# A change to a kernel

A Trainium2 kernel in raw Bass. Each change is traced through the code before it is run; then its result is given, and at the end why.

## The inputs

From the reference program:

~~~python
kernel_name = 'mk_vit_tower_cls_d2_tok_img1024_r4_d2a70d'
~~~

The reference program's inputs, by name, type and shape:

~~~text
x: float32 [32, 3, 84, 84]
cls_tok: float32 [1, 1, 256]
L0_tok_W: float32 [768, 256]
L0_attn_Wq: float32 [256, 256]
L0_attn_bq: float32 [256]
L0_attn_Wk: float32 [256, 256]
L0_attn_bk: float32 [256]
L0_attn_Wv: float32 [256, 256]
L0_attn_bv: float32 [256]
L0_attn_Wo: float32 [256, 256]
L0_attn_bo: float32 [256]
L0_ffn_ln_scale: float32 [256]
L0_ffn_ln_bias: float32 [256]
L0_ffn_attn_w: float32 [256, 256]
L0_ffn_attn_b: float32 [256]
L0_ffn_gate_w: float32 [8, 256]
L0_ffn_w1: float32 [8, 256, 1024]
L0_ffn_b1: float32 [8, 1024]
L0_ffn_w2: float32 [8, 1024, 256]
L0_ffn_b2: float32 [8, 256]
L0_ffn_next_w: float32 [256, 256]
L0_ffn_next_b: float32 [256]
L1_attn_mask: int32 [4, 512]
L1_attn_Wq: float32 [256, 256]
L1_attn_bq: float32 [256]
L1_attn_Wk: float32 [256, 256]
L1_attn_bk: float32 [256]
L1_attn_Wv: float32 [256, 256]
L1_attn_bv: float32 [256]
L1_attn_Wo: float32 [256, 256]
L1_attn_bo: float32 [256]
L1_ffn_gate_w: float32 [256, 32]
L1_ffn_shared_gate_w: float32 [256, 512]
L1_ffn_shared_up_w: float32 [256, 512]
L1_ffn_shared_down_w: float32 [512, 256]
L1_ffn_routed_gate_w: float32 [32, 256, 512]
L1_ffn_routed_up_w: float32 [32, 256, 512]
L1_ffn_routed_down_w: float32 [32, 512, 256]
~~~

## The kernel

This version passes the check below. Parts that the changes do not touch are left out, as marked.

~~~python
from contextlib import ExitStack
import numpy as np
import concourse.bass as bass
from concourse import mybir
F32 = mybir.dt.float32
BF16 = mybir.dt.bfloat16
I32 = mybir.dt.int32
ALU = mybir.AluOpType
ACT = mybir.ActivationFunctionType
AX = mybir.AxisListType
IMAGES, POSITIONS, D = 32, 26, 256
TOKENS = IMAGES * POSITIONS
GROUPS = 8
GT = TOKENS // GROUPS
GI = IMAGES // GROUPS
DC = D // 128
# ... lines 17 to 21 left out
EXPERTS = 32
HEADS, HD = 16, 16
# ... lines 24 to 28 left out
STRIP = 32
LANES = 128 // STRIP
MAX_STRIPS = (TOKENS - EXPERTS) // STRIP + EXPERTS
MAX_QUADS = -(-MAX_STRIPS // LANES)
STILL = 7
WINDOW_PARTS = (0, 1, 3)
BLOCKS = MAX_QUADS + 2
SORTED = BLOCKS * 128
SLOTS = 8
# ... lines 38 to 44 stand in the diff
SHARED_AT = ((), (), (), (2,), (3, 4), (5, 6, 7), (), ())
ROUND = float(2 ** 23)
XROW = D + 1
# ... lines 48 to 54 stand in the diff
QUAD = LANES + 1
NTABLE = T_QUAD + 16 * QUAD
T_MORE, T_FEEDS = NTABLE, NTABLE + 1
BASE = SLOTS * SLOT
# ... lines 59 to 72 stand in the diff
          ident_in, masks_in, tri_in, route_in, out):
    sorted_x = nc.dram_tensor("sorted_x", (SORTED, XROW), F32, kind="Internal").ap()
    with ExitStack() as ctx:
        def sb(name, shape, dt=F32):
            return ctx.enter_context(nc.sbuf_tensor(name, shape, dt))
        def sem(name):
            return ctx.enter_context(nc.semaphore(name))
        arena = sb("arena", [128, ARENA])
        at = [4 * 4096]
        def carve(n):
            at[0] += n
            return arena[:, at[0] - n:at[0]]
        ring = arena[:, 0:4 * 4096].rearrange("p (s n) -> p s n", s=4)
        feeds_s = arena[:, 0:BASE]
# ... lines 87 to 104 left out
        bcol_s = carve(NBCOL)
        bo1_s = carve(D)
        ident = sb("ident", [128, 128])
        masks = carve(256 + 2 * GT)
        tri = sb("tri", [GT, 3 * GT + 128], BF16)
# ... lines 110 to 118 left out
        route = quad[:, 3840:3840 + NROUTE]
        q1, kE, kO = qT, kT, xA
        vrow = sb("vrow", [128, GROUPS, XROW])
        xw = vrow
# ... lines 123 to 134 left out
        flat7 = rows7[:, :, :].rearrange("p a d -> p (a d)")
        big = flat7[0:GT, 1024:1280].rearrange("p (g e) -> p g e", e=EXPERTS)
# ... lines 137 to 148 left out
        valT = flat5[:, HALF:HALF + DC * GT].rearrange("p (c t) -> p c t", c=DC)
# ... lines 150 to 156 stand in the diff
        own = sb("own", [128, 32 + MAX_QUADS])
        target = sb("target", [128, SPILLS + 1], I32)
        live = sb("live", [128, 2, SPILLS])
# ... lines 160 to 182 stand in the diff
        def gcol(g):
            return slice(g * GT, (g + 1) * GT)
# ... lines 185 to 192 left out
        def lagged(steps, stages):
            for t in range(steps):
                for stage, lag in stages:
                    if 0 <= t - lag < GROUPS:
                        stage(t - lag)
        def more_quads(engine):
            return engine.value_load(table[0:1, T_MORE:T_MORE + 1], min_val=1, max_val=MAX_QUADS - STILL)
        def weights_of(engine, q):
            at = q * QUAD + T_QUAD
# ... lines 202 to 208 stand in the diff
            return lanes[:, PLACE[u], 0:THIRD]
        def up_of(u):
            return lanes[:, PLACE[u], THIRD:2 * THIRD]
        def down_of(u, parity):
            return odd_down[u] if parity else lanes[:, PLACE[u], 2 * THIRD:LANE]
        block = ctx.enter_context(nc.Block())
        @block.sync
        def _(sp):
            sp.dma_start(tokw_s[:, :, :], tokw).then_inc(s["tokw_in"], 16)
            for i in range(4):
                sp.dma_start(pat[:, 2 * i:2 * i + 2, :], patches[:, 2 * i:2 * i + 2, :]).then_inc(pat_in[i], 16)
# ... lines 220 to 231 left out
            sp.dma_start(w1o_s[:, :, :], w1o).then_inc(s["w1_in"], 16)
            for e in range(2, 4):
                sp.dma_start(ring[:, e, :], experts0[e]).then_inc(ring_in[e], 16)
            sp.dma_start(gate_s[:, :, :], gate).then_inc(s["gate_in"], 16)
            sp.dma_start(shared_s[:, :], shared).then_inc(s["shared_in"], 16)
            sp.dma_start(tri[:, :], tri_in).then_inc(s["tri_in"], 16)
            sp.wait_ge(s["tail_zero"], 1)
            sp.dma_start(sorted_x.rearrange("(r p) c -> p r c", p=128),
                         zrow.unsqueeze(1).to_broadcast([128, BLOCKS, XROW])).then_inc(s["blank_in"], 16)
            sp.dma_start(out[TOKENS:, :].rearrange("(r p) c -> p r c", p=128),
                         zrow[:, 0:D].unsqueeze(1).to_broadcast([128, SPILLS, D])).then_inc(s["blank_in"], 16)
# ... lines 243 to 263 stand in the diff
                                                                              skip_runtime_bounds_check_because=IN_TABLE)
                e = nc.s_assert_within(e, 0, EXPERTS - 1, skip_runtime_bounds_check_because=IN_TABLE)
                return e, at, nc.s_assert_within(free, 1, MAX_QUADS + 1)
            def feed(of, lane):
                e, at, free = of
                sp.wait_ge(s["copied_dve"], free)
                sp.wait_ge(s["copied_act"], free)
                sp.dma_start(feeds_s[:, bass.ds(at, SLOT)], experts1[bass.ds(e, 1)].rearrange("e p n -> (e p) n")).then_inc(lane_in[lane], 16)
# ... lines 272 to 293 stand in the diff
            def rows(b, lhs, rhs, chunks, col=0):
                for c in range(chunks):
                    a = lhs(c)
                    last = mm(P[b][0:a.shape[1], col:col + D], a, rhs(c), start=(c == 0), stop=(c == chunks - 1))
                return last
            def tok(g):
                if g % 2 == 0:
                    pe.wait_ge(pat_in[g // 2], 16)
# ... lines 302 to 392 left out
            def down(g):
# ... lines 394 to 401 left out
                last.then_inc(s["down_done"], 1)
# ... lines 403 to 405 left out
            def den(g):
                pe.wait_ge(s["qz_ready"], g + 1)
                if g == 0:
                    pe.wait_ge(s["nx_sum"], GROUPS)
# ... lines 410 to 415 stand in the diff
                last.then_inc(s["den_done"], 1)
# ... lines 417 to 579 left out
            pe.wait_ge(s["table_ready"], 1)
            def window_here(q):
                if q in WINDOW_PARTS:
                    pe.wait_ge(windows_in[WINDOW_PARTS.index(q)], 16)
                if q == STILL:
                    pe.wait_ge(l_window_in, 16)
                    pe.wait_ge(s["l_added"], 16)
            def next_xt(q):
                window_here(q)
# ... lines 589 to 594 stand in the diff
                pe.wait_ge(s["gatew_in"], 2 * (q + 1))
                if q >= 1:
                    pe.wait_ge(s["sgate_ready"], q)
                strips(0, gate_of).then_inc(s["gate_done"], 1)
# ... lines 599 to 601 left out
                strips(2, up_of).then_inc(s["up1_done"], 1)
# ... lines 603 to 606 left out
                if q >= 1:
# ... lines 608 to 611 left out
                        pe.wait_ge(s["y_ready"], q - 1)
# ... lines 613 to 622 stand in the diff
                    pe.wait_ge(s[n], i + (STILL + 2))
                pe.wait_ge(s["l_y_ready"], i + 1)
                down_strips(STILL % 2).then_inc(s["l_dn_done"], 1)
# ... lines 626 to 631 stand in the diff
        @block.scalar
        def _(act):
            A = nc.scalar.activation
# ... lines 635 to 641 left out
            act.wait_ge(s["bias_in"], 16)
# ... lines 643 to 709 left out
            def spread_evac(g):
# ... lines 711 to 713 left out
                A(spr, P[5][:, 32:32 + DC * GT].rearrange("p (c t) -> p c t", c=DC), ACT.Copy).then_inc(s["spr_ready"], 1)
            def relu_scores(g):
# ... lines 716 to 720 left out
                for r in range(2, 4):
# ... lines 722 to 727 stand in the diff
            def scale_rows(first, end):
                for g in range(first, end):
                    A(x3[0:GT, g, :], x3[0:GT, g, :], ACT.Copy, scale=lgm[:, GROUPS + g:GROUPS + g + 1]).then_inc(s["xs_scaled"], 1)
            nc.scalar.nop().then_inc(s["copied_act"], 1)
            def copy_third(where, n, to):
                return A(to, third(where, n), ACT.Copy)
            for n in range(2 * IC):
                if n == 2 * IC - 2:
                    act.wait_ge(s["table_ready"], 1)
                    need, where = weights_of(act, 0)
                    act.wait_ge(s["loaded"], need)
# ... lines 739 to 742 left out
                if n == 1:
                    act.wait_ge(s["topv_ready"], 1)
                    A(lgm[:, GROUPS:2 * GROUPS], lgm[:, 0:GROUPS], ACT.Sigmoid).then_inc(s["score_ready"], 1)
                    act.wait_ge(s["score_ready"], 1)
# ... lines 747 to 752 left out
                A(zB[:, n % 2, :], bank(n % 2, HALF), ACT.Silu).then_inc(s["silu0_done"], 1)
            def xT_evac():
                return A(xT, bank(4, DC, 128), ACT.Copy)
            def hT_evac():
# ... lines 757 to 762 stand in the diff
            need, where = weights_of(act, 1)
            for q in range(STILL + 1):
# ... lines 765 to 768 left out
                if q < STILL:
                    act.wait_ge(s["loaded"], need)
                    copy_third(where[2], 0, gate_of(2))
                    copy_third(where[3], 0, gate_of(3)).then_inc(s["gatew_in"], 1)
                    act.wait_ge(s["xt_done"] if q + 1 < STILL else s["l_xt_done"], q + 2 if q + 1 < STILL else 1)
                    act.wait_ge(s["up1_done"], q + 1)
                    xT_evac().then_inc(s["xT_ready"], 1)
                    copy_third(where[2], 1, up_of(2)).then_inc(s["upw_in"], 1)
                if q >= 1:
                    act.wait_ge(s["dn_done"], q)
                if q < STILL:
                    copy_third(where[2], 2, down_of(2, (q + 1) % 2)).then_inc(s["copied_act"], 1)
                    act.wait_ge(s["ht_done"], q + 1)
# ... lines 782 to 799 stand in the diff
                silu_gate().then_inc(s["l_sgate_ready"], 1)
        @block.vector
        def _(dve):
            V = nc.vector
            chain = [0]
            def link(ins):
                chain[0] += 1
                ins.then_inc(s["vec"], 1)
                dve.wait_ge(s["vec"], chain[0])
# ... lines 809 to 913 left out
            def scan1(g):
# ... lines 915 to 921 left out
                V.tensor_tensor(qz[:, :, :], qz[:, :, :], q1[:, :, gcol(g)], ALU.mult).then_inc(s["qz_ready"], 1)
# ... lines 923 to 929 left out
            lagged(GROUPS + 2, [(nx_evac, 2), (xa_evac, 1), (h2_norm, 2), (h1_norms, 0), (but_last(z_evac), 3), (but_last(v_evac), 3), (attention_front, 1),
                                (eo_evac, 1), (h2_bias, 2)])
            def inverse(g):
# ... lines 933 to 938 stand in the diff
            def val_norm(g):
# ... lines 940 to 943 left out
                V.tensor_tensor(valT, bank(4, DC, GT), spr, ALU.mult).then_inc(s["val_ready"], 1)
            def mask_scores(g):
# ... lines 946 to 954 left out
            def h3_moments(g):
                dve.wait_ge(s["wo1_done"], g + 1)
                dve.wait_ge(s["h_biased"], g + 1)
                V.tensor_tensor(h[:, g, :], h[:, g, :], P[6][0:GT, 0:D], ALU.add).then_inc(s["h0_ready"], 1)
                dve.wait_ge(s["h0_ready"], 2 * GROUPS + g + 1)
                moments(h[:, g, :])
            def x3_scale(g):
                normalise(h[:, g, :], x3[0:GT, g, :], "x3_ready")
            def last_group(g):
# ... lines 964 to 967 left out
            def features(g):
# ... lines 969 to 979 stand in the diff
            dve.wait_ge(s["topv_ready"], 1)
            link(V.tensor_tensor(big[:, :, :], logits, per_group(0), ALU.is_equal))
# ... lines 982 to 989 stand in the diff
                dve.wait_ge(s["silu0_done"], n + 1)
                V.tensor_tensor(hidT[:, m, half * HALF:(half + 1) * HALF], zB[:, n % 2, :], bank(2 + n % 2, HALF), ALU.mult)\
                    .then_inc(s["hid_ready"], 1)
# ... lines 993 to 1064 stand in the diff
            V.tensor_copy(table[:, T_QUAD:NTABLE], P[4][0:1, 256:256 + 16 * QUAD]).then_inc(s["table_ready"], 1)
            def mul():
                return V.tensor_tensor(hw, sg, P[2][:, :], ALU.mult)
            def y_evac(to):
                return V.tensor_copy(to, P[3][:, 0:D])
            def copy_gate(where):
                V.tensor_copy(gate_of(0), third(where[0], 0))
                return V.tensor_copy(gate_of(1), third(where[1], 0))
            def copy_up(where):
                V.tensor_copy(up_of(0), third(where[0], 1))
                V.tensor_copy(up_of(1), third(where[1], 1))
                return V.tensor_copy(up_of(3), third(where[3], 1))
# ... lines 1077 to 1080 left out
            def shared_rows(g):
                dve.wait_ge(s["sd_done"], g + 1)
                V.tensor_tensor(h[:, g, :], h[:, g, :], P[6 + g % 2][0:GT, 0:D], ALU.add).then_inc(s["h_final"], 1)
            def aim_static():
                for part in windows_in:
# ... lines 1086 to 1097 stand in the diff
            copy_gate(where).then_inc(s["gatew_in"], 1)
            hidden(5)
            copy_up(where).then_inc(s["upw_in"], 1)
# ... lines 1101 to 1106 left out
            for q in range(STILL + 1):
# ... lines 1108 to 1115 left out
                if q < STILL:
                    dve.wait_ge(s["loaded"], need)
                    copy_gate(where).then_inc(s["gatew_in"], 1)
                    copy_up(where).then_inc(s["upw_in"], 1)
# ... lines 1120 to 1124 left out
                if q >= 1:
                    dve.wait_ge(s["dn_done"], q)
                    y_evac(xw[:, q - 1, 0:D]).then_inc(s["y_ready"], 1)
                if q < STILL:
# ... lines 1129 to 1147 stand in the diff
                dve.wait_ge(s["l_aimed"], i + 1)
                V.scalar_tensor_tensor(target[:, SPILLS:], live[:, 1, STILL:], live[:, 0, STILL:], route[:, C_SPILL + STILL:C_SPILL + SPILLS],
                                       ALU.mult, ALU.add).then_inc(s["l_aim_ready"], 1)
# ... lines 1151 to 1157 stand in the diff
        def _(pool):
            nc.gpsimd.memset(zrow, 0.0).then_inc(s["tail_zero"], 1)
# ... lines 1160 to 1167 left out
            pool.wait_ge(s["slot_ready"], 1)
            pool.wait_ge(s["blank_in"], 32)
            for g in range(GROUPS):
                pool.wait_ge(s["xs_scaled"], g + 1)
# ... lines 1172 to 1180 stand in the diff
                    .then_inc(done, 16)
            pool.dma_start(xw[:, STILL, 0:128], sorted_x[STILL * 128:(STILL + 1) * 128, 0:128]).then_inc(l_window_in, 16)
            pool.dma_start(xw[:, STILL, 128:], sorted_x[STILL * 128:(STILL + 1) * 128, 128:]).then_inc(s["l_added"], 16)
            for g in range(GROUPS):
# ... lines 1185 to 1211 stand in the diff
    import numpy as _np
# ... lines 1213 to 1221 left out
    pt = _np.concatenate([_np.zeros((32, 1, 768), pt.dtype), pt], axis=1)
    pt = pt.reshape(GROUPS, GT, FC, 128).transpose(3, 0, 2, 1).reshape(128, GROUPS, FC * GT)
    cls = _np.zeros((GI, POSITIONS, D), _np.float32)
    cls[:, 0] = a["cls_tok"].reshape(1, D)
# ... lines 1226 to 1242 stand in the diff
    tri[:, :GT] = t[:, None] < t[None]
# ... lines 1244 to 1256 stand in the diff
    def experts(gw, uw, dw):
        n = gw.shape[0]
        parts = [w.reshape(n, -1, 128, w.shape[-1]).transpose(0, 2, 1, 3).reshape(n, 128, -1) for w in (gw, uw, dw) if w is not None]
        return _np.concatenate(parts, axis=2)
    feeds = {
# ... lines 1262 to 1282 left out
    inverse = _np.argsort(order)
    return got[inverse]
~~~

## The check

Each version is built for the chip and then run in the instruction-level simulator with its race detector on. The run must end, and the outputs must be finite and agree with the reference within bounds. A version can fail by a data race, a semaphore race, a deadlock, NaN or inf, wrong values, a read of memory that it has not written, or a refusal by the build. The simulator fills memory that was never written with NaN and refuses most reads of bytes that still belong to an earlier tile.

## Change 1, to the kernel above

~~~diff
--- before.py
+++ after.py
@@ -38,7 +38,9 @@
 TURNS = EXPERTS // SLOTS
 THIRD = DC * INNER
 SLOT = 2 * DC * INNER + IC * D
-FEEDS = (EXPERTS - SLOTS - 1) // 2
+EARLY = 6
+LOOK = 4
+FEEDS = (EXPERTS - 2) // 2
 SPILLS = STILL + 1
 ROWS_FIRST = 5
 SHARED_FIRST = 2
@@ -48,7 +50,7 @@
 IN_TABLE = "VectorE bounds each entry when it makes the table"
 BQ0, BK0, LNS, LNB, AB, BQ1, BK1, B2, B1 = 0, 2, 4, 6, 8, 10, 12, 14, 30
 EVEN, ODD = B1 + GROUPS * HC, B1 + GROUPS * HC + 1
-NBCOL = ODD + 1
+C_IOTA = ODD + 1
 BV0, BO0, NXB, BV1, BO1 = range(5)
 FEED = 3
 T_QUAD = FEED * EXPERTS
@@ -59,14 +61,13 @@
 LANE = 3 * THIRD
 HOLD = BASE + LANES * LANE
 ARENA = HOLD + IC * TOKENS + SLOT
-C_IOTA = 0
 C_K = C_IOTA + EXPERTS
 C_QUAD = C_K + 1
 C_RING = C_QUAD + MAX_QUADS
 C_FEED = C_RING + TURNS
-C_POS = C_FEED + FEEDS
-C_ID = C_POS + 1
-C_SPILL = C_ID + GROUPS
+C_ID = C_FEED + FEEDS
+NBCOL = C_ID + GROUPS
+C_SPILL = 0
 C_SPILL1 = C_SPILL + SPILLS
 NROUTE = C_SPILL1 + SPILLS
 def tower(nc, patches, cls, tokw, w0, wx, w1a, w1o, gate, shared, experts0, experts1, bcol, brow,
@@ -150,7 +151,14 @@
         onehot_b = sb("onehot_b", [GT, GROUPS, EXPERTS], BF16)
         lgm = carve(6 * GROUPS)[0:GT, :]
         slot_i = sb("slot_i", [GT, GROUPS], I32)
-        rt = carve(8 * EXPERTS).rearrange("p (a e) -> p a e", a=8)
+        ranks = flat7[:, 0:640].rearrange("p (a e) -> p a e", a=10)
+        chosen, visits, load, ends, scratch64, zeros64 = (ranks[:, i, :] for i in range(6))
+        strips_of, raw = ranks[:, 6, 0:EXPERTS], ranks[:, 6, EXPERTS:]
+        others, seen = ranks[:, 7, 0:EXPERTS], ranks[:, 7, EXPERTS:]
+        seen_rank, scratch32 = ranks[:, 8, 0:EXPERTS], ranks[:, 8, EXPERTS:]
+        first_lg, first_max = ranks[0:GT, 9, 0:EXPERTS], ranks[0:GT, 9, EXPERTS:EXPERTS + 1]
+        first_of = scratch32
+        early_at = sb("early_at", [1, EARLY], I32)
         table = sb("table", [1, NTABLE + 2], I32)
         tcol = sb("tcol", [128, 5])
         tfl = sb("tfl", [1, MAX_QUADS + FEEDS + 2])
@@ -160,23 +168,25 @@
         idb = vrow[0:GT, :, D:XROW]
         rexp = x2[:, 1, :]
         P = [ctx.enter_context(nc.psum_tensor(f"P{i}", [128, 512], F32)) for i in range(8)]
-        names = ("consts ident_in cls_in pat_in tokw_in w0_in wx_in w1_in gate_in shared_in bias_in brow_in route_in tri_in "
+        names = ("consts ident_in cls_in tokw_in w0_in wx_in w1_in gate_in shared_in bias_in brow_in route_in tri_in "
                  "zeroed tail_zero vpad_zero vec var_ready rstd_ready "
                  "tok_done h0_ready trA_done xA_ready "
                  "qk0_done z0_sum z0_ready exp0_done qk0_ready v0_done v0_ready att_done att_ready oT_done oT_ready "
                  "wo_done n_ready wo_read tr1_done nT_ready n2T_ready xa_done xaT_ready up_done gelu_done down_done eoT_ready "
                  "nx_done nx_sum nx_gelu x2_ready tr2_done x2T_ready qk1_done z1_ready v1_done v1_ready h_biased "
                  "m1_ready exp1_done q1_ready z_scan qz_ready den_done den_read rden_ready rexp_ready spread_done spr_ready k1_ready sc_done sc_ready relu_ready av_done val_ready wo1_done x3_ready tr3_done x3T_ready lg_done "
-                 "onehot_ready prefix_done score_ready topv_ready slot_ready feeds_ready feeds_done feeds_table blocks_ready table_done table_ready xs_scaled "
+                 "look onehot_ready prefix_done score_ready topv_ready slot_ready feeds_ready feeds_done feeds_table blocks_ready table_done table_ready xs_scaled "
                  "sg_done silu0_done hid_ready sd_done h_final blank_in "
                  "loaded copied_dve copied_act gatew_in upw_in xt_done xT_ready gate_done up1_done sgate_ready hw_ready ht_done hT_ready dn_done y_ready "
                  "l_xt_done l_xT_ready l_gate_done l_up_done l_sgate_ready l_hw_ready l_ht_done l_hT_ready l_dn_done l_y_ready "
-                 "aim_ready l_aimed l_aim_ready l_added l_gatew_in l_target_ready l_turn stored").split()
+                 "aim_ready l_aimed l_aim_ready l_added l_gatew_in l_upw_in l_target_ready l_turn stored").split()
         s = {n: sem(n) for n in names}
         ring_in = [sem(f"ring_in{i}") for i in range(4)]
         lane_in = [sem(f"lane_in{i}") for i in range(2)]
+        early_in = [sem(f"early_in{i}") for i in range(EARLY // 2)]
         windows_in = [sem(f"windows_in{i}") for i in range(len(WINDOW_PARTS))]
         l_window_in = sem("l_window_in")
+        l_rows_in = sem("l_rows_in")
         added = sem("added")
         pat_in = [sem(f"pat_in{i}") for i in range(4)]
         xs_sent = sem("xs_sent")
@@ -202,7 +212,7 @@
             row = table[0:1, at:at + QUAD] if isinstance(q, int) else table[0:1, bass.ds(at, QUAD)]
             _, found = nc.values_load_multi_w_load_instructions(row, engines=[engine.engine], min_val=0, max_val=(SLOTS - 1) * SLOT,
                                                                 skip_runtime_bounds_check_because=IN_TABLE)
-            return nc.s_assert_within(found[LANES], 1, EXPERTS + 1), found[0:LANES]
+            return nc.s_assert_within(found[LANES], 1, EXPERTS + EARLY), found[0:LANES]
         def third(where, n):
             return feeds_s[:, bass.ds(where + n * THIRD, THIRD)]
         def gate_of(u):
@@ -243,21 +253,20 @@
             for e in range(4, GROUPS):
                 sp.wait_ge(s["down_done"], e - 3)
                 sp.dma_start(ring[:, e - 4, :], experts0[e]).then_inc(ring_in[e - 4], 16)
-            def early(e):
-                sp.dma_start(feeds_s[:, e * SLOT:(e + 1) * SLOT], experts1[e]).then_inc(lane_in[e % 2], 16)
-            for e, group in ((0, 5), (1, 6), (2, 7), (3, 7), (4, 8), (5, 8)):
-                sp.wait_ge(s["down_done"], group)
-                early(e)
+            sp.wait_ge(s["down_done"], GROUPS)
             sp.wait_ge(s["nx_sum"], GROUPS)
             sp.wait_ge(s["v1_ready"], GROUPS)
-            early(6)
-            early(7)
+            sp.wait_ge(s["look"], 3)
+            _, first_experts = nc.values_load_multi_w_load_instructions(early_at[:, :], engines=[sp.engine], min_val=0, max_val=EXPERTS - 1,
+                                                                        skip_runtime_bounds_check_because=IN_TABLE)
+            for k in range(EARLY):
+                sp.dma_start(feeds_s[:, k * SLOT:(k + 1) * SLOT], experts1[bass.ds(first_experts[k], 1)].rearrange("e p n -> (e p) n"))\
+                    .then_inc(early_in[k // 2], 16)
             sp.wait_ge(s["sc_done"], GROUPS)
             sp.dma_start(route[:, :], route_in).then_inc(s["route_in"], 16)
-            for lane in range(2):
-                sp.wait_ge(lane_in[lane], 16 * SLOTS // 2)
-            nc.sync.nop().then_inc(s["loaded"], 1)
-            sp.wait_ge(s["feeds_table"], 1)
+            for k in range(EARLY // 2):
+                sp.wait_ge(early_in[k], 32)
+                nc.sync.nop().then_inc(s["loaded"], 2)
             def entry(n):
                 row = table[0:1, FEED * n:FEED * (n + 1)] if isinstance(n, int) else table[0:1, bass.ds(n * FEED, FEED)]
                 _, (e, at, free) = nc.values_load_multi_w_load_instructions(row, engines=[sp.engine], min_val=0, max_val=(SLOTS - 1) * SLOT,
@@ -272,22 +281,28 @@
             def window(i):
                 q, end = (WINDOW_PARTS + (STILL,))[i:i + 2]
                 sp.dma_start(xw[:, q:end, :], sorted_x[q * 128:end * 128, :].rearrange("(r p) c -> p r c", p=128)).then_inc(windows_in[i], 16)
-            feed(entry(0), 0)
-            second = entry(1)
-            feed(second, 1)
             sp.wait_ge(xs_sent, 16 * GROUPS)
             for i in range(len(WINDOW_PARTS)):
                 window(i)
+            sp.wait_ge(s["feeds_table"], 1)
+            feed(entry(0), 0)
+            feed(entry(1), 1)
             feeds = sp.value_load(table[0:1, T_FEEDS:T_FEEDS + 1], min_val=1, max_val=FEEDS)
             with sp.Fori(0, feeds) as r:
                 for j in range(2):
                     of = entry(r * 2 + (j + 2))
-                    sp.wait_ge(lane_in[j], 16 * (r + (SLOTS // 2 + 1)))
+                    sp.wait_ge(lane_in[j], 16 * (r + 1))
                     nc.sync.nop().then_inc(s["loaded"], 1)
                     feed(of, j)
             for j in range(2):
-                sp.wait_ge(lane_in[j], 16 * (feeds + (SLOTS // 2 + 1)))
+                sp.wait_ge(lane_in[j], 16 * (feeds + 1))
                 nc.sync.nop().then_inc(s["loaded"], 1)
+            sp.wait_ge(s["table_ready"], 1)
+            more = more_quads(sp)
+            with sp.Fori(0, more) as i:
+                sp.wait_ge(s["l_xt_done"], i + 1)
+                sp.wait_ge(s["l_aim_ready"], i + 1)
+                sp.dma_start(xw[:, STILL, :], sorted_x[bass.ds(i * 128 + (STILL + 1) * 128, 128), :]).then_inc(l_rows_in, 16)
         @block.tensor
         def _(pe):
             mm = nc.tensor.matmul
@@ -410,6 +425,12 @@
                     pe.wait_ge(s["eoT_ready"], GROUPS)
                 if g >= 1:
                     pe.wait_ge(s["spr_ready"], g)
+                if g == LOOK + 1:
+                    pe.wait_ge(s["look"], 1)
+                    mm(P[5][:, 256:256 + EXPERTS], tri[:, GT:GT + 128], onehot_b[:, 0, :], start=True, stop=True)
+                if g == LOOK + 2:
+                    pe.wait_ge(s["look"], 2)
+                    mm(P[5][0:1, 288:288 + EARLY], tcol[0:EXPERTS, 2:3], ident[0:EXPERTS, 0:EARLY], start=True, stop=True)
                 for c in range(DC):
                     last = mm(P[5][0:GT, c * HEADS // DC:(c + 1) * HEADS // DC], qz[:, c, :],
                               masks[:, bass.ds(128 + 2 * GT, HEADS // DC, HD)], start=True, stop=True)
@@ -589,6 +610,7 @@
                 if q >= 1:
                     pe.wait_ge(s["xT_ready"], q)
                 xt(q).then_inc(s["xt_done" if q < STILL else "l_xt_done"], 1)
+            more = more_quads(pe)
             next_xt(0)
             for q in range(STILL + 1):
                 pe.wait_ge(s["xT_ready"], q + 1)
@@ -613,10 +635,9 @@
                     down_strips((q - 1) % 2).then_inc(s["dn_done"], 1)
                 pe.wait_ge(s["hw_ready"], q + 1)
                 ht().then_inc(s["ht_done" if q < STILL else "l_ht_done"], 1)
-            more = more_quads(pe)
             pe.wait_ge(s["y_ready"], STILL)
             with pe.Fori(0, more) as i:
-                pe.wait_ge(l_window_in, 16 * (i + 2))
+                pe.wait_ge(l_rows_in, 16 * (i + 1))
                 xt(STILL).then_inc(s["l_xt_done"], 1)
                 pe.wait_ge(s["l_hT_ready"], i + 1)
                 for n in ("copied_dve", "copied_act"):
@@ -626,6 +647,7 @@
                 pe.wait_ge(s["l_xT_ready"], i + 1)
                 pe.wait_ge(s["l_gatew_in"], 2 * (i + 1))
                 strips(0, gate_of).then_inc(s["l_gate_done"], 1)
+                pe.wait_ge(s["l_upw_in"], 2 * (i + 1))
                 strips(2, up_of).then_inc(s["l_up_done"], 1)
                 pe.wait_ge(s["l_hw_ready"], i + 1)
                 ht().then_inc(s["l_ht_done"], 1)
@@ -722,6 +744,8 @@
                     A(S[0:GT, g % 2, r * 4 * GT:(r + 1) * 4 * GT], P[r][0:GT, 0:4 * GT], ACT.Relu).then_inc(s["relu_ready"], 1)
             def x3_evac(g):
                 act.wait_ge(s["tr3_done"], g + 1)
+                if g == LOOK - 3:
+                    A(first_lg, P[7][0:GT, DC * GT:DC * GT + EXPERTS], ACT.Copy)
                 A(x3T[:, :, gcol(g)], bank(7, DC, GT), ACT.Copy).then_inc(s["x3T_ready"], 1)
             lagged(GROUPS + 3, [(spread_evac, 1), (lambda g: g > 1 and k_evac(g), 0), (x3_evac, 3),
                                 (lambda g: 0 < g < GROUPS - 1 and exp1(g + 1), 0), (relu_scores, 0), (expand, 0)])
@@ -757,6 +781,7 @@
                 return A(hT, P[1][:, :], ACT.Copy)
             def silu_gate():
                 return A(sg, P[0][:, :], ACT.Silu)
+            more = more_quads(act)
             act.wait_ge(s["xt_done"], 1)
             xT_evac().then_inc(s["xT_ready"], 1)
             copy_third(where[2], 2, down_of(2, 0)).then_inc(s["copied_act"], 1)
@@ -782,18 +807,16 @@
                     hT_evac().then_inc(s["hT_ready"], 1)
                     if q + 2 <= STILL:
                         need, where = weights_of(act, q + 2)
-            act.wait_ge(s["up1_done"], STILL + 1)
-            more = more_quads(act)
             with act.Fori(0, more) as i:
                 need, where = weights_of(act, i + (STILL + 1))
                 act.wait_ge(s["l_ht_done"], i + 1)
                 hT_evac().then_inc(s["l_hT_ready"], 1)
                 act.wait_ge(s["loaded"], need)
                 copy_third(where[2], 0, gate_of(2))
-                copy_third(where[3], 0, gate_of(3))
+                copy_third(where[3], 0, gate_of(3)).then_inc(s["l_gatew_in"], 1)
                 act.wait_ge(s["l_xt_done"], i + 2)
                 xT_evac().then_inc(s["l_xT_ready"], 1)
-                copy_third(where[2], 1, up_of(2)).then_inc(s["l_gatew_in"], 1)
+                copy_third(where[2], 1, up_of(2)).then_inc(s["l_upw_in"], 1)
                 act.wait_ge(s["l_dn_done"], i + 1)
                 copy_third(where[2], 2, down_of(2, STILL % 2)).then_inc(s["copied_act"], 1)
                 act.wait_ge(s["l_gate_done"], i + 1)
@@ -933,6 +956,10 @@
                 dve.wait_ge(s["den_done"], g + 1)
                 if g >= 1:
                     dve.wait_ge(s["rexp_ready"], g)
+                if g == LOOK + 1:
+                    V.tensor_scalar(seen, P[5][:, 256:256 + EXPERTS], 0.0, None, ALU.is_gt)
+                if g == LOOK + 2:
+                    V.tensor_copy(early_at[:, :], P[5][0:1, 288:288 + EARLY]).then_inc(s["look"], 1)
                 V.tensor_scalar_add(rden, P[5][0:GT, 0:HEADS], 1e-6).then_inc(s["den_read"], 1)
                 dve.wait_ge(s["den_read"], g + 1)
                 V.reciprocal(rden, rden).then_inc(s["rden_ready"], 1)
@@ -969,11 +996,25 @@
                 if g > 1:
                     elu1(g)
                     scan1(g)
-            lagged(GROUPS + 2, [(features, 0), (val_norm, 1), (h3_moments, 2), (inverse, 0), (mask_scores, 0), (x3_scale, 2), (last_group, 0)])
+            at_k = bcol_s[:, C_K:C_K + 1]
+            def first_look(g):
+                if g == LOOK:
+                    dve.wait_ge(s["x3T_ready"], LOOK - 2)
+                    V.memset(zeros64, 0.0)
+                    link(V.tensor_reduce(first_max, first_lg, AX.X, ALU.max))
+                    V.tensor_scalar(onehot_b[:, 0, :], first_lg, first_max, None, ALU.is_ge).then_inc(s["look"], 1)
+                if g == LOOK + 1:
+                    link(V.tensor_tensor_scan(seen_rank, seen, zeros64[:, 0:EXPERTS], 0.0, ALU.add, ALU.add))
+                    link(V.tensor_scalar(scratch32, seen_rank, at_k, None, ALU.is_le))
+                    link(V.tensor_reduce(own[:, 0:1], scratch32, AX.X, ALU.add))
+                    V.tensor_scalar_min(tcol[:, 2:3], own[:, 0:1], float(EXPERTS - 1)).then_inc(s["look"], 1)
+                if g == LOOK + 2:
+                    link(V.scalar_tensor_tensor(chosen[:, 0:EXPERTS], seen_rank, float(EARLY), seen, ALU.is_le, ALU.mult))
+                    V.tensor_scalar(others, chosen[:, 0:EXPERTS], 0.0, None, ALU.is_equal)
+            lagged(GROUPS + 2, [(features, 0), (val_norm, 1), (h3_moments, 2), (inverse, 0), (first_look, 0), (mask_scores, 0), (x3_scale, 2), (last_group, 0)])
             logits = P[7][0:GT, DC * GT:DC * GT + 256].rearrange("p (g e) -> p g e", e=EXPERTS)
-            iota = route[0:GT, C_IOTA:C_IOTA + EXPERTS].unsqueeze(1).to_broadcast([GT, GROUPS, EXPERTS])
+            iota = bcol_s[0:GT, C_IOTA:C_IOTA + EXPERTS].unsqueeze(1).to_broadcast([GT, GROUPS, EXPERTS])
             dve.wait_ge(s["lg_done"], GROUPS)
-            dve.wait_ge(s["route_in"], 16)
             def per_group(col):
                 return lgm[:, col * GROUPS:(col + 1) * GROUPS].unsqueeze(2).to_broadcast([GT, GROUPS, EXPERTS])
             V.tensor_reduce(lgm[:, 0:GROUPS], logits, AX.X, ALU.max).then_inc(s["topv_ready"], 1)
@@ -982,8 +1023,7 @@
             link(V.tensor_tensor(big[:, :, :], big[:, :, :], iota, ALU.mult))
             link(V.tensor_reduce(lgm[:, 2 * GROUPS:3 * GROUPS], big[:, :, :], AX.X, ALU.min))
             V.tensor_tensor(onehot_b[:, :, :], iota, per_group(2), ALU.is_equal).then_inc(s["onehot_ready"], 1)
-            V.tensor_copy(idb[:, :, 0], route[0:GT, C_ID:C_ID + GROUPS])
-            V.memset(rt[:, 7, :], 0.0)
+            V.tensor_copy(idb[:, :, 0], bcol_s[0:GT, C_ID:C_ID + GROUPS])
             nc.vector.nop().then_inc(s["copied_dve"], 1)
             def hidden(n):
                 m, half = n // 2, n % 2
@@ -993,72 +1033,64 @@
             hidden(0)
             dve.wait_ge(s["onehot_ready"], 1)
             dve.wait_ge(s["prefix_done"], 1)
-            count = rt[:, 6, :]
             rank, first, slot = (lgm[:, i * GROUPS:(i + 1) * GROUPS] for i in (3, 4, 5))
-            link(V.tensor_copy(count, P[5][:, 256:256 + EXPERTS]))
-            V.tensor_scalar(rt[:, 5, :], count, 1.0 / STRIP, (STRIP - 1) / (2.0 * STRIP), ALU.mult, ALU.add)
+            two = "p (a e) -> p a e"
+            V.tensor_scalar(raw, P[5][:, 256:256 + EXPERTS], 1.0 / STRIP, (STRIP - 1) / (2.0 * STRIP), ALU.mult, ALU.add)
+            V.scalar_tensor_tensor(chosen[:, EXPERTS:], P[5][:, 256:256 + EXPERTS], 0.0, others, ALU.is_gt, ALU.mult)
             link(V.tensor_tensor(big[:, :, :], P[4][0:GT, 0:256].rearrange("p (g e) -> p g e", e=EXPERTS), onehot_b[:, :, :], ALU.mult))
-            V.tensor_scalar(rt[:, 2, :], rt[:, 5, :], ROUND, ROUND, ALU.add, ALU.subtract)
-            link(V.tensor_reduce(rank, big[:, :, :], AX.X, ALU.add))
-            link(V.tensor_tensor_scan(rt[:, 3, :], rt[:, 2, :], rt[:, 7, :], 0.0, ALU.add, ALU.add))
-            link(V.tensor_tensor(rt[:, 4, :], rt[:, 3, :], rt[:, 2, :], ALU.subtract))
-            link(V.tensor_tensor(big[:, :, :], onehot_b[:, :, :], rt[0:GT, 4, :].unsqueeze(1).to_broadcast([GT, GROUPS, EXPERTS]), ALU.mult))
+            link(V.tensor_scalar(strips_of, raw, ROUND, ROUND, ALU.add, ALU.subtract))
+            V.tensor_reduce(rank, big[:, :, :], AX.X, ALU.add)
+            link(V.tensor_tensor(load.rearrange(two, a=2), chosen.rearrange(two, a=2),
+                                 strips_of.unsqueeze(1).to_broadcast([128, 2, EXPERTS]), ALU.mult))
+            link(V.tensor_tensor_scan(ends, load, zeros64, 0.0, ALU.add, ALU.add))
+            link(V.tensor_tensor(scratch64, ends, load, ALU.subtract))
+            link(V.tensor_tensor(scratch64, scratch64, chosen, ALU.mult))
+            link(V.tensor_tensor(first_of, scratch64[:, 0:EXPERTS], scratch64[:, EXPERTS:], ALU.add))
+            link(V.tensor_tensor(big[:, :, :], onehot_b[:, :, :], first_of[0:GT, :].unsqueeze(1).to_broadcast([GT, GROUPS, EXPERTS]), ALU.mult))
             link(V.tensor_reduce(first, big[:, :, :], AX.X, ALU.add))
             link(V.scalar_tensor_tensor(slot, first, float(STRIP), rank, ALU.mult, ALU.add))
             V.tensor_copy(slot_i[:, :], slot).then_inc(s["slot_ready"], 1)
             hidden(1)
-            at_k = route[:, C_K:C_K + 1]
-            used, visits, hits = rt[:, 0, :], rt[:, 1, :], rt[:, 1, SLOTS - 1:SLOTS]
-            place, scratch8 = own[:, 8:8 + SLOTS], own[:, 8 + SLOTS:8 + 2 * SLOTS]
-            ids8 = own[:, 8 + 2 * SLOTS:8 + 3 * SLOTS]
-            V.tensor_scalar_add(ids8, route[:, C_IOTA:C_IOTA + SLOTS], 64.0)
-            link(V.tensor_scalar(used, count, 0.0, None, ALU.is_gt))
-            link(V.tensor_tensor_scan(visits, used, rt[:, 7, :], 0.0, ALU.add, ALU.add))
-            V.tensor_tensor(rt[:, 4, :], visits, used, ALU.subtract)
-            V.tensor_tensor(own[:, 1:2], at_k, hits, ALU.add)
-            link(V.scalar_tensor_tensor(place, visits[:, 0:SLOTS], 2.0, ids8, ALU.mult, ALU.subtract))
-            link(V.tensor_scalar(place, place, hits, float(SLOTS - 1), ALU.subtract, ALU.add))
-            V.tensor_scalar(rt[:, 5, :], visits, own[:, 1:2], None, ALU.is_le)
-            link(V.tensor_tensor(place, place, used[:, 0:SLOTS], ALU.mult))
-            link(V.tensor_tensor(scratch8, ids8, visits[:, 0:SLOTS], ALU.subtract))
-            V.tensor_reduce(own[:, 2:3], rt[:, 5, :], AX.X, ALU.add)
-            link(V.tensor_tensor(place, place, scratch8, ALU.add))
-            V.tensor_scalar_add(own[:, 1:2], own[:, 1:2], float(-SLOTS))
-            link(V.scalar_tensor_tensor(scratch8, place, route[:, C_POS:C_POS + 1], ids8, ALU.is_equal, ALU.mult))
+            hits, total = visits[:, EXPERTS - 1:EXPERTS], visits[:, 2 * EXPERTS - 1:2 * EXPERTS]
+            turns = own[:, 4:4 + TURNS]
+            def in_ring(rank_col, to):
+                link(V.tensor_scalar(turns, bcol_s[:, C_RING:C_RING + TURNS], rank_col, None, ALU.is_le))
+                link(V.tensor_reduce(own[:, 2:3], turns, AX.X, ALU.add))
+                link(V.scalar_tensor_tensor(own[:, 3:4], own[:, 2:3], float(-SLOTS), rank_col, ALU.mult, ALU.add))
+                return V.tensor_scalar(to, own[:, 3:4], float(SLOT), None, ALU.mult)
+            link(V.tensor_tensor_scan(visits, chosen, zeros64, 0.0, ALU.add, ALU.add))
+            V.tensor_tensor(scratch64, visits, chosen, ALU.subtract)
+            link(V.tensor_tensor(own[:, 0:1], at_k, hits, ALU.add))
+            V.tensor_scalar(scratch32, visits[:, EXPERTS:], own[:, 0:1], None, ALU.is_le)
+            link(V.tensor_scalar_add(own[:, 1:2], own[:, 0:1], float(-SLOTS)))
+            link(V.scalar_tensor_tensor(scratch64, scratch64, own[:, 1:2], load, ALU.is_le, ALU.mult))
+            V.tensor_reduce(own[:, 2:3], scratch32, AX.X, ALU.add)
+            link(V.tensor_reduce(own[:, 1:2], scratch64, AX.X, ALU.add))
+            quads = own[:, 32:32 + MAX_QUADS]
             V.tensor_scalar_min(tcol[:, 2:3], own[:, 2:3], float(EXPERTS - 1))
-            link(V.tensor_reduce(own[:, 3:4], scratch8, AX.X, ALU.add))
-            link(V.scalar_tensor_tensor(rt[:, 4, :], rt[:, 4, :], own[:, 1:2], rt[:, 2, :], ALU.is_le, ALU.mult))
-            V.tensor_scalar(tcol[:, 3:4], own[:, 3:4], float(SLOT), None, ALU.mult)
-            link(V.tensor_reduce(own[:, 1:2], rt[:, 4, :], AX.X, ALU.add))
-            quads = own[:, 32:32 + MAX_QUADS]
-            link(V.tensor_scalar(quads, route[:, C_QUAD:C_QUAD + MAX_QUADS], own[:, 1:2], None, ALU.is_lt))
-            link(V.tensor_reduce(own[:, 0:1], quads, AX.X, ALU.add))
-            V.tensor_scalar_add(tcol[:, 4:5], own[:, 0:1], 1.0).then_inc(s["feeds_ready"], 1)
+            link(V.tensor_scalar(quads, bcol_s[:, C_QUAD:C_QUAD + MAX_QUADS], own[:, 1:2], None, ALU.is_lt))
+            in_ring(own[:, 0:1], tcol[:, 3:4])
+            link(V.tensor_reduce(own[:, 1:2], quads, AX.X, ALU.add))
+            V.tensor_scalar_add(tcol[:, 4:5], own[:, 1:2], 1.0).then_inc(s["feeds_ready"], 1)
             hidden(2)
             some, rounds = tfl[:, 0:FEEDS], tfl[:, FEEDS:FEEDS + 1]
-            link(V.tensor_scalar(some, route[0:1, C_FEED:C_FEED + FEEDS], rt[0:1, 1, SLOTS - 1:SLOTS], None, ALU.add))
-            link(V.tensor_scalar(some, some, rt[0:1, 1, EXPERTS - 1:EXPERTS], None, ALU.is_lt))
+            link(V.tensor_scalar(some, bcol_s[0:1, C_FEED:C_FEED + FEEDS], visits[0:1, EXPERTS - 1:EXPERTS], None, ALU.add))
+            link(V.tensor_scalar(some, some, visits[0:1, 2 * EXPERTS - 1:2 * EXPERTS], None, ALU.is_lt))
             link(V.tensor_reduce(rounds, some, AX.X, ALU.add))
             V.tensor_scalar(table[:, T_FEEDS:T_FEEDS + 1], rounds, 1.0, None, ALU.max)
-            link(V.scalar_tensor_tensor(rt[:, 5, :], rt[:, 3, :], at_k, used, ALU.is_le, ALU.mult))
-            V.tensor_scalar_add(own[:, 1:2], visits[:, EXPERTS - 1:EXPERTS], -1.0)
+            link(V.scalar_tensor_tensor(scratch64, ends, at_k, chosen, ALU.is_le, ALU.mult))
+            V.tensor_scalar_add(own[:, 1:2], total, -1.0)
             dve.wait_ge(s["feeds_done"], 1)
             V.tensor_copy(table[:, 0:T_QUAD], P[5][0:1, 288:288 + T_QUAD]).then_inc(s["feeds_table"], 1)
             hidden(3)
-            link(V.tensor_reduce(own[:, 0:1], rt[:, 5, :], AX.X, ALU.add))
-            link(V.scalar_tensor_tensor(own[:, 0:1], own[:, 0:1], own[:, 1:2], hits, ALU.min, ALU.subtract))
-            V.tensor_scalar(tcol[:, 1:2], own[:, 0:1], 2.0, 1.0, ALU.add, ALU.max)
-            link(V.tensor_scalar_add(own[:, 0:1], own[:, 0:1], float(SLOTS)))
-            turns = own[:, 4:4 + TURNS]
-            link(V.tensor_scalar(turns, route[:, C_RING:C_RING + TURNS], own[:, 0:1], None, ALU.is_le))
-            link(V.tensor_reduce(own[:, 2:3], turns, AX.X, ALU.add))
-            link(V.scalar_tensor_tensor(own[:, 0:1], own[:, 2:3], float(-SLOTS), own[:, 0:1], ALU.mult, ALU.add))
-            link(V.scalar_tensor_tensor(scratch8, place, own[:, 0:1], ids8, ALU.is_equal, ALU.mult))
-            link(V.tensor_reduce(own[:, 3:4], scratch8, AX.X, ALU.add))
-            V.tensor_scalar(tcol[:, 0:1], own[:, 3:4], float(SLOT), None, ALU.mult).then_inc(s["blocks_ready"], 1)
+            link(V.tensor_reduce(own[:, 0:1], scratch64, AX.X, ALU.add))
+            link(V.tensor_scalar(own[:, 0:1], own[:, 0:1], own[:, 1:2], None, ALU.min))
+            link(V.tensor_scalar(own[:, 1:2], own[:, 0:1], hits, None, ALU.subtract))
+            V.tensor_scalar_add(tcol[:, 1:2], own[:, 1:2], float(EARLY + 1))
+            in_ring(own[:, 0:1], tcol[:, 0:1]).then_inc(s["blocks_ready"], 1)
             hidden(4)
             all_quads, loops = tfl[:, FEEDS + 1:FEEDS + 1 + MAX_QUADS], tfl[:, FEEDS + 1 + MAX_QUADS:]
-            link(V.tensor_scalar(all_quads, route[0:1, C_QUAD:C_QUAD + MAX_QUADS], rt[0:1, 3, EXPERTS - 1:EXPERTS], None, ALU.is_lt))
+            link(V.tensor_scalar(all_quads, bcol_s[0:1, C_QUAD:C_QUAD + MAX_QUADS], ends[0:1, 2 * EXPERTS - 1:2 * EXPERTS], None, ALU.is_lt))
             link(V.tensor_reduce(loops, all_quads, AX.X, ALU.add))
             V.tensor_scalar(table[:, T_MORE:T_MORE + 1], loops, float(-STILL), 1.0, ALU.add, ALU.max)
             dve.wait_ge(s["table_done"], 1)
@@ -1086,12 +1118,14 @@
                     dve.wait_ge(part, 16)
                 dve.wait_ge(l_window_in, 16)
                 dve.wait_ge(s["l_added"], 16)
+                dve.wait_ge(s["route_in"], 16)
                 ids8 = xw[:, 0:SPILLS, D]
                 V.tensor_scalar(live[:, 0, :], ids8, 0.0, None, ALU.is_gt)
                 link(V.tensor_tensor(live[:, 1, :], ids8, route[:, C_SPILL1:C_SPILL1 + SPILLS], ALU.subtract))
                 link(V.tensor_tensor(live[:, 1, :], live[:, 1, :], live[:, 0, :], ALU.mult))
                 V.tensor_tensor(target[:, 0:SPILLS], live[:, 1, :], route[:, C_SPILL:C_SPILL + SPILLS], ALU.add).then_inc(s["aim_ready"], 1)
             dve.wait_ge(s["table_ready"], 1)
+            more = more_quads(dve)
             need, where = weights_of(dve, 0)
             dve.wait_ge(s["loaded"], need)
             dve.wait_ge(s["xs_scaled"], GROUPS)
@@ -1129,19 +1163,19 @@
                     copy_down(where, (q + 1) % 2).then_inc(s["copied_dve"], 1)
                     if q + 2 <= STILL:
                         need, where = weights_of(dve, q + 2)
-            more = more_quads(dve)
+            nc.vector.nop().then_inc(s["l_aim_ready"], 1)
             nc.vector.nop().then_inc(s["l_y_ready"], 1)
             nc.vector.nop().then_inc(s["l_turn"], 1)
             nc.vector.nop().then_inc(s["l_target_ready"], 1)
             with dve.Fori(0, more) as i:
                 need, where = weights_of(dve, i + (STILL + 1))
                 dve.wait_ge(s["loaded"], need)
-                copy_gate(where)
-                copy_up(where).then_inc(s["l_gatew_in"], 1)
+                copy_gate(where).then_inc(s["l_gatew_in"], 1)
                 dve.wait_ge(s["l_dn_done"], i + 1)
                 y_evac(y_last).then_inc(s["l_y_ready"], 1)
+                copy_up(where).then_inc(s["l_upw_in"], 1)
                 copy_down(where, STILL % 2).then_inc(s["copied_dve"], 1)
-                dve.wait_ge(l_window_in, 16 * (i + 2))
+                dve.wait_ge(l_rows_in, 16 * (i + 1))
                 ids = xw[:, STILL, D:XROW]
                 V.tensor_scalar(live[:, 0, STILL:], ids, 0.0, None, ALU.is_gt)
                 V.tensor_tensor(live[:, 1, STILL:], ids, route[:, C_SPILL1 + STILL:C_SPILL1 + SPILLS], ALU.subtract).then_inc(s["l_aimed"], 1)
@@ -1151,7 +1185,7 @@
                 dve.wait_ge(s["l_sgate_ready"], i + 1)
                 dve.wait_ge(s["l_up_done"], i + 1)
                 mul().then_inc(s["l_hw_ready"], 1)
-                dve.wait_ge(s["l_aim_ready"], i + 1)
+                dve.wait_ge(s["l_aim_ready"], i + 2)
                 dve.wait_ge(s["l_added"], 16 * (i + 2))
                 V.tensor_copy(target[:, STILL:SPILLS], target[:, SPILLS:]).then_inc(s["l_target_ready"], 1)
         @block.gpsimd
@@ -1172,9 +1206,6 @@
                 pool.indirect_dma_start(sorted_x, bass.IndirectOffsetOnAxis(ap=slot_i[:, g:g + 1], axis=0), vrow[0:GT, g, :], None)\
                     .then_inc(xs_sent, 16)
             pool.wait_ge(xs_sent, 16 * GROUPS)
-            def window(r):
-                rows_r = slice(r * 128, (r + 1) * 128) if isinstance(r, int) else bass.ds(r * 128, 128)
-                pool.dma_start(xw[:, STILL, :], sorted_x[rows_r, :]).then_inc(l_window_in, 16)
             def add_rows(c, done):
                 y = xw[:, c, 0:D] if c < STILL else y_last
                 pool.indirect_dma_start(out, bass.IndirectOffsetOnAxis(ap=target[:, c:c + 1], axis=0), y, None, compute_op=ALU.add)\
@@ -1185,27 +1216,20 @@
                 pool.wait_ge(s["h_final"], g + 1)
                 pool.dma_start(out[gcol(g), :], h[:, g, :]).then_inc(s["stored"], 16)
             pool.wait_ge(s["table_ready"], 1)
+            more = more_quads(pool)
             for r in range(STILL):
                 if r == 0:
                     pool.wait_ge(s["aim_ready"], 1)
                     pool.wait_ge(s["stored"], 16 * GROUPS)
-                if r == STILL - 1:
-                    pool.wait_ge(s["l_xt_done"], 1)
-                    window(STILL + 1)
                 pool.wait_ge(s["y_ready"], r + 1)
                 add_rows(r, added)
-            more = more_quads(pool)
             with pool.Fori(0, more) as i:
                 pool.wait_ge(s["l_turn"], i + 1)
                 pool.wait_ge(s["l_target_ready"], i + 1)
                 pool.wait_ge(s["l_y_ready"], i + 2)
                 nc.gpsimd.tensor_tensor(rstd[0:1, :], mhalf[0:1, :], mhalf[0:1, :], ALU.subtract).then_inc(s["l_turn"], 1)
                 add_rows(STILL, s["l_added"])
-                pool.wait_ge(s["l_xt_done"], i + 2)
-                pool.wait_ge(s["l_aim_ready"], i + 1)
-                window(i + (STILL + 2))
             pool.wait_ge(added, 16 * STILL)
-            pool.wait_ge(l_window_in, 16 * (more + 2))
             pool.wait_ge(s["l_added"], 16 * (more + 1))
 _OUT = (TOKENS + SPILLS * 128, D)
 def kernel(**inputs):
@@ -1226,17 +1250,23 @@
     cls = cls.reshape(GT, D)
     def col(v):
         return v.reshape(-1, 128).T
-    parity = (_np.arange(128) // HD) % 2
+    p, t = _np.arange(128), _np.arange(GT)
+    konst = _np.zeros((128, NBCOL - C_IOTA), _np.float32)
+    konst[:, :EXPERTS] = _np.arange(EXPERTS) - 64
+    konst[:, C_K - C_IOTA] = p
+    konst[:, C_QUAD - C_IOTA:C_RING - C_IOTA] = LANES * _np.arange(MAX_QUADS)
+    konst[:, C_RING - C_IOTA:C_FEED - C_IOTA] = SLOTS * (1 + _np.arange(TURNS))
+    konst[:, C_FEED - C_IOTA:C_ID - C_IOTA] = 2 + 2 * _np.arange(FEEDS)
+    konst[:GT, C_ID - C_IOTA:] = 1 + GT * _np.arange(GROUPS)[None] + t[:, None]
+    parity = (p // HD) % 2
     bcol = _np.concatenate([
         col(a["L0_attn_bq"]), col(a["L0_attn_bk"]), col(a["L0_ffn_ln_scale"]), col(a["L0_ffn_ln_bias"]),
         col(a["L0_ffn_attn_b"]), col(a["L1_attn_bq"]), col(a["L1_attn_bk"]), col(a["L0_ffn_b2"]), col(a["L0_ffn_b1"]),
-        (parity == 0)[:, None], (parity == 1)[:, None]], axis=1).astype(_np.float32)
+        (parity == 0)[:, None], (parity == 1)[:, None], konst], axis=1).astype(_np.float32)
     brow = _np.stack([a["L0_attn_bv"], a["L0_attn_bo"], a["L0_ffn_next_b"], a["L1_attn_bv"], a["L1_attn_bo"]])
-    p = _np.arange(128)
     masks = _np.zeros((128, 256 + 2 * GT), _np.float32)
     masks[:, 128 + 2 * GT:] = p[:, None] // HD == p[None] // HD
     masks[:, :128] = p[:, None] // IMAGES == p[None] // IMAGES
-    t = _np.arange(GT)
     masks[:, 128 + GT:128 + 2 * GT] = t % POSITIONS != 0
     masks[:GT, 128:128 + GT] = (t[:, None] // POSITIONS == t[None] // POSITIONS) & (t[:, None] <= t[None])
     tri = _np.ones((GT, 3 * GT + 128), _np.float32)
@@ -1244,13 +1274,6 @@
     tri[:, GT + 128:2 * GT + 128] = t[:, None] == t[None]
     tri[:, 2 * GT + 128:] = _np.where(masks[:GT, 128:128 + GT] > 0, 0.0, -3e38)
     route = _np.zeros((128, NROUTE), _np.float32)
-    route[:, C_IOTA:C_IOTA + EXPERTS] = _np.arange(EXPERTS) - 64
-    route[:, C_K] = p
-    route[:, C_QUAD:C_QUAD + MAX_QUADS] = LANES * _np.arange(MAX_QUADS)
-    route[:, C_RING:C_RING + TURNS] = SLOTS * (1 + _np.arange(TURNS))
-    route[:, C_FEED:C_FEED + FEEDS] = 2 + 2 * _np.arange(FEEDS)
-    route[:, C_POS] = p % SLOTS
-    route[:GT, C_ID:C_ID + GROUPS] = 1 + GT * _np.arange(GROUPS)[None] + t[:, None]
     spill = TOKENS + 128 * _np.arange(SPILLS)[None] + p[:, None]
     route[:, C_SPILL:C_SPILL + SPILLS] = spill
     route[:, C_SPILL1:C_SPILL1 + SPILLS] = spill + 1
~~~

### Trace

1. The diff in order, by what it touches.
 - Constants: EARLY=6, LOOK=4, FEEDS 11→15; routing constants move from `route` to `bcol_s`.
 - `rt` (carved) becomes `ranks` in `flat7[:, 0:640]`; `early_at` is new.
 - Semaphores `look`, `l_upw_in`, `early_in` (3) and `l_rows_in` are new; `pat_in` leaves the names.
 - SP: six expert slots chosen at run time, feeds after the windows, a tail loop loading rows.
 - PE: two matmuls into P[5] in `den`; new tail waits.
 - ACT: `first_lg` from P[7]; tail semaphores split.
 - DVE: `seen`, `early_at`, `first_look`, a rewritten table, a reordered tail.
 - Pool: windows removed. Host: `konst` joins `bcol`.

2. Sizes. MAX_STRIPS = 800/32+32 = 57, MAX_QUADS = 15. The constants take 32+1+15+TURNS 4+15+8 = 75 columns, and the host builds `NBCOL - C_IOTA` columns, so the widths agree. `rt` returned 256 carved columns, so the carve shrinks. The list `pat_in[i]` is separate from the dropped name. `ranks` needs ten rows of 64 = 640; `big` begins at 1024, so the two are disjoint. What else lives in `rows7` is in omitted lines, so nothing is concluded from it.

3. Is `first_lg` valid when read? `x3_evac(1)` waits `tr3_done` 2, then copies P[7] columns 208 to 239, which are group 0 of `logits`. The same bank holds the transpose that ACT evacuates next. If `lg(0)` could run after `tr3(1)`, it would already collide with that evacuation in bank 7; the shared bank therefore puts it earlier, and matmuls complete in issue order. The next PE use of the bank needs `x3T_ready`, attached to the second ACT instruction. DVE waits `x3T_ready` ≥ LOOK-2 = 2, precisely that increment. Closed.

4. Can `look` hang? At t=4 DVE runs `inverse(4)`, then `first_look(4)` waits for `x3_evac(1)`, which ACT runs at t=4, before `relu_scores(4)` and `expand(4)`. Of those later ACT stages `expand(4)` feeds spread(4), so PE must issue tr3(1) before anything that needs them. PE `den(5)` first waits `spr_ready` 5, which ACT gives at t=5, again after `x3_evac(1)`. Hence `look` 1 arrives. `look` 2 comes from `first_look(5)`, before DVE asks for `den_done` 7; `look` 3 comes from `inverse(6)`. All three increments are DVE's, in order. No cycle here.

5. P[5] accesses. At g=5 the matmul writes columns 256 to 287 after `spr_ready` 5, so DVE's and ACT's older reads are over. DVE reads them into `seen` after `den_done` 6, before `den_read` and `rden_ready`, which the next spread needs. At g=6 `tcol[0:32, 2:3]` against `ident[0:32, 0:6]` gives one row of six values, columns 288 to 293; DVE copies it after `den_done` 7. The Trainium skill's PSUM page says `first_mm` clears written bits, not data; each of these is a single start/stop matmul, so no open partial sum in them is harmed. `tcol[:, 2:3]` is rewritten only after `den_done` 8. Closed.

6. Early selection values. `seen_rank` is the cumulative seen count; counting entries ≤ p gives the index of seen expert p, clamped to 31. `chosen` takes ranks ≤ 6 among seen. With hits=6, visits 0..5 occupy slots 0..5 and feed k occupies (k+6) mod 8. `need` is v-hits+7: v=0 gives 1, v=5 gives 6, the first feed 7. `loaded` reaches 2, 4, 6 through the `early_in` waits of 32, then one per feed. With hits=4 the clamped duplicates fill slots 4 and 5, and feeds overwrite them after SP waited for those loads. The largest need, hits=1 and v=31, is 37, within EXPERTS+EARLY=38. FEEDS: 2+2r < 31 allows 15 rounds; the last entry is 31, inside the table.

7. DVE chains without `link`. `raw` and `chosen[:, 32:]` are followed by a linked `big` before their readers. `scratch64 = visits - chosen` is followed by two links. `scratch32` is read by the reduce after links. `own[:, 2:3]` is read into `tcol` before `in_ring` rewrites it. `others` and `zeros64` are separated from readers by many waits. PSUM operands: each instruction has one PSUM tensor input at most. The Trainium skill warns that a bare same-engine read-after-write is stale, but each such edge here has a wait between.

8. Is `bcol_s` still intact when its constants are read? Reads end before `table_ready`, while lane copies by ACT and DVE begin after it. Feeds into slots 6 and 7 begin at `feeds_table`, while `all_quads` still reads C_QUAD. Carving starts at 16384 and `bcol_s` follows omitted carves, so its exact place is unprinted; the old code filled slots 6 and 7 as early as `v1_ready`, while layer-1 work was going on. No overlap can be shown.

9. Tail handshake. SP trip 0 waits `l_xt_done` 1 and `l_aim_ready` 1 (the nop, after linked reads of `ids8`), then loads rows 1024 to 1151; PE and DVE wait `l_rows_in` 16. DVE makes `l_aim_ready` 2 and SP trip 1 takes it with `l_xt_done` 2. The last trip, i=7, reads block 15 of 17. `l_gatew_in` gets one each from DVE and ACT; neither reaches its next increment before gate i is done, because DVE needs `l_sgate_ready` and ACT `l_gate_done`. For `l_upw_in`, DVE passes `l_up_done` and ACT the next `l_ht_done`. The dropped ACT wait on `up1_done` is covered by `l_ht_done` 1, later on PE. `y_last` is rewritten only after `l_added`.

10. Does SP, with its row loads behind all feeds, block? A feed waits `copied` ≥ free. Static work copies quad 7 at q=6, giving 1+8 = 9, without tail rows. Copying quad 8 needs `l_dn_done` 1, which needs `l_rows_in`, which SP issues only after the feeds. So a feed with free ≥ 10 hangs. This requires more than 32 strips among visits up to about total-9. Twenty-four visits averaging 26 tokens take roughly 26 to 34 strips; with fewer experts used, the count drops faster. Thus the cycle exists only for crowded, skewed routing; the printed lines do not give the routing.

11. Weighing. The one real hazard is step 10's data-dependent cycle, which ordinary routing stays under. The riskiest new access, `first_lg` from bank 7, is closed by `tr3_done` and the `x3T_ready` wait. The forecast is a pass, with a hang as the main alternative.

Verdict before the run: it passes the check (chance of passing: 68 in 100).

### Result

The version passed the check. It also gave the right result on a Trainium2 chip.

## Why change 1 passed

A near version failed with a semaphore race:

~~~text
SemaphoreRace: SP (I-135) waits for semaphore $239 lane_in0 >= 16, which can be met by SP (I-106) (incremented it to 16) and also by SP (I-126) (incremented it to 48): on hardware the wait may pass after either.
~~~

From that version to this one (the hunks that bear on the fault; 5 others are left out):

~~~diff
--- before.py
+++ after.py
@@ -184,4 +184,5 @@
         ring_in = [sem(f"ring_in{i}") for i in range(4)]
         lane_in = [sem(f"lane_in{i}") for i in range(2)]
+        early_in = [sem(f"early_in{i}") for i in range(EARLY // 2)]
         windows_in = [sem(f"windows_in{i}") for i in range(len(WINDOW_PARTS))]
         l_window_in = sem("l_window_in")
@@ -256,15 +257,15 @@
             sp.wait_ge(s["nx_sum"], GROUPS)
             sp.wait_ge(s["v1_ready"], GROUPS)
-            sp.wait_ge(s["early_ready"], 1)
+            sp.wait_ge(s["look"], 3)
             _, first_experts = nc.values_load_multi_w_load_instructions(early_at[:, :], engines=[sp.engine], min_val=0, max_val=EXPERTS - 1,
                                                                         skip_runtime_bounds_check_because=IN_TABLE)
             for k in range(EARLY):
                 sp.dma_start(feeds_s[:, k * SLOT:(k + 1) * SLOT], experts1[bass.ds(first_experts[k], 1)].rearrange("e p n -> (e p) n"))\
-                    .then_inc(lane_in[k % 2], 16)
+                    .then_inc(early_in[k // 2], 16)
             sp.wait_ge(s["sc_done"], GROUPS)
             sp.dma_start(route[:, :], route_in).then_inc(s["route_in"], 16)
-            for k in range(EARLY):
-                sp.wait_ge(lane_in[k % 2], 16 * (k // 2 + 1))
-                nc.sync.nop().then_inc(s["loaded"], 1)
+            for k in range(EARLY // 2):
+                sp.wait_ge(early_in[k], 32)
+                nc.sync.nop().then_inc(s["loaded"], 2)
             def entry(n):
                 row = table[0:1, FEED * n:FEED * (n + 1)] if isinstance(n, int) else table[0:1, bass.ds(n * FEED, FEED)]
@@ -291,9 +292,9 @@
                 for j in range(2):
                     of = entry(r * 2 + (j + 2))
-                    sp.wait_ge(lane_in[j], 16 * (r + (EARLY // 2 + 1)))
+                    sp.wait_ge(lane_in[j], 16 * (r + 1))
                     nc.sync.nop().then_inc(s["loaded"], 1)
                     feed(of, j)
             for j in range(2):
-                sp.wait_ge(lane_in[j], 16 * (feeds + (EARLY // 2 + 1)))
+                sp.wait_ge(lane_in[j], 16 * (feeds + 1))
                 nc.sync.nop().then_inc(s["loaded"], 1)
             sp.wait_ge(s["table_ready"], 1)
~~~

The easiest place to break was the completion count of the six early loads. Each `early_in[k // 2]` receives exactly two loads, 16 + 16 = 32, and its only wait is `sp.wait_ge(early_in[k], 32)`. No partial count is ever waited for, so only both loads together meet it, and `loaded` then rises by 2.

`lane_in` now counts feeds alone. Trip r waits for `16 * (r + 1)` before `feed(of, j)` issues that lane's next load, so one load per lane is in flight.

The near version sent the six loads to `lane_in[k % 2]`, so lane 0 took k = 0, 2, 4 with all three in flight, then waited for 16, 32 and 48 in turn. The message names that: I-135 waits for `lane_in0 >= 16`, which I-106 (to 16) or I-126 (to 48) can meet. The rule comes from the message and from the Trainium skill's DMA page, which says that loads in flight sharing one semaphore can fill each other's count. On a chip `loaded` could have released slot 0 before its bytes landed (not run).

The kernel before the change also sent its eight early loads to `lane_in`, but waited only for the full `16 * SLOTS // 2` = 64 before any feed.

The trace in hindsight. Step 6 came nearest: it has `loaded` reach 2, 4, 6 through waits of 32. It never asked which increments could meet a wait, so the decisive risk was passed over, and step 11 named `first_lg` instead.

Step 3 rests on left-out `lg` and `tr3` lines, and step 8 on the unprinted place of `bcol_s`; the pass shows no fault from either on the tested input.

The cycle of step 10 recounts: the static quads bring the copies to 9, so a feed with `free` of 10 would wait behind rows that SP issues later. The passing version has it. The run shows only that the tested routing stays under it; other routing was not run.

To carry over. Where a change regroups DMA loads over semaphores, list for every wait the loads in flight on that semaphore, and check that the awaited value counts all of them, or that each load it does not count is ordered after the wait or after the loads it counts.
